# A change to a kernel

A Trainium2 kernel in raw Bass. Each change is traced through the code before it is run; then its result is given, and at the end why.

## The inputs

From the reference program:

~~~python
kernel_name = 'mk_sandwich_d1_jaxref_r8_410b5a'
~~~

The reference program's inputs, by name, type and shape:

~~~text
L0_attn_u: float32 [1, 2048, 128]
L0_attn_w_in: float32 [384, 128]
L0_attn_b_in: float32 [384]
L0_attn_conv_w: float32 [384, 3]
L0_attn_conv_b: float32 [384]
L0_attn_w1: float32 [64, 33]
L0_attn_b1: float32 [64]
L0_attn_w2: float32 [256, 64]
L0_attn_b2: float32 [256]
L0_attn_filt_bias: float32 [2, 128]
L0_attn_filt_decay: float32 [2, 128]
L0_attn_w_out: float32 [128, 128]
L0_attn_b_out: float32 [128]
L0_ffn_wq: float32 [128, 128]
L0_ffn_bq: float32 [128]
L0_ffn_wk: float32 [128, 128]
L0_ffn_bk: float32 [128]
L0_ffn_wv: float32 [128, 128]
L0_ffn_bv: float32 [128]
L0_ffn_wo: float32 [128, 128]
L0_ffn_bo: float32 [128]
L0_ffn_ln1_g: float32 [128]
L0_ffn_ln1_b: float32 [128]
L0_ffn_ln2_g: float32 [128]
L0_ffn_ln2_b: float32 [128]
L0_ffn_wr: float32 [128, 8]
L0_ffn_w1: float32 [8, 128, 512]
L0_ffn_b1: float32 [8, 512]
L0_ffn_w2: float32 [8, 512, 128]
L0_ffn_b2: float32 [8, 128]
~~~

## The kernel

This version passes the check below. Parts that the changes do not touch are left out, as marked.

~~~python
from contextlib import ExitStack
import numpy as np
import concourse.bass as bass
from concourse import mybir
ALU = mybir.AluOpType
ACT = mybir.ActivationFunctionType
# ... lines 7 to 12 stand in the diff
ORDER, EMB, HID = 2, 33, 64
FREQ = 10.0
LN_EPS = 1e-5
BANK = 512
NB = 8
# ... lines 18 to 25 left out
NH, HD = 16, 8
NE, FF = 8, 512
# ... lines 28 to 77 left out
def chain(eng, s):
    count = [0]
    def link(ins):
        count[0] += 1
        ins.then_inc(s, 1)
        eng.wait_ge(s, count[0])
    return link
class Norm:
    def __init__(self, nc, sb, sem, name):
        self.stats = sb(name + "_stats", [P, NT, 6], F32)
        self.mv = sb(name + "_mv", [P, NT, 2], F32)
        self.rstd = sb(name + "_rstd", [P, NT], F32)
# ... lines 90 to 98 stand in the diff
        dve.tensor_scalar(self.rstd[:, :], self.mv[:, :, 1], LN_EPS, None, ALU.add).then_inc(self.var_ready, 1)
    def scalar_sqrt(self, act):
        act.wait_ge(self.var_ready, 1)
        act.activation(self.rstd[:, :], self.rstd[:, :], ACT.Sqrt).then_inc(self.std_ready, 1)
    def vector_apply(self, dve, link, out, x):
# ... lines 104 to 111 left out
class Units:
    def __init__(self):
        self.who, self.base = [], {}
# ... lines 115 to 119 left out
    def taken(self, who, below):
        return sum(x in (who, "B") for x in self.who[:below])
def hyena(nc, a, x1, ident):
# ... lines 123 to 144 left out
    with ExitStack() as ctx:
        def sb(name, shape, dt=F32):
            return ctx.enter_context(nc.sbuf_tensor("hy_" + name, shape, dt))
        def sem(name):
            return ctx.enter_context(nc.semaphore("hy_" + name))
        ps = ctx.enter_context(nc.psum_tensor("hy_ps", [P, NB, BANK], F32))
# ... lines 151 to 172 left out
        w1 = sb("w1", [HID, EMB])
        w2 = sb("w2", [P, 2, HID])
        b1 = sb("b1", [HID, 1])
# ... lines 176 to 199 left out
        pe_unit = sem("pe_unit")
# ... lines 201 to 215 left out
        def taken(eng, below):
            if n := u.taken("A", below):
                eng.wait_ge(act_taken, n)
            if n := u.taken("D", below):
                eng.wait_ge(dve_taken, n)
# ... lines 221 to 224 left out
        block = ctx.enter_context(nc.Block())
# ... lines 226 to 242 left out
        def _(sp):
            for j, v in enumerate(tiles_of(a["u"])):
                sp.dma_start(x1[H1 * j:H1 * j + H1, :, :], v).then_inc(x_loaded, 16)
            sp.wait_ge(tables_loaded, 16 * len(tables))
            sp.dma_start(m_fwd[:, :, :].rearrange("p a b -> p (a b)"), a["c_fwd"]).then_inc(fwd_loaded, 16)
            sp.dma_start(m_inv[:, :, :].rearrange("p a b -> p (a b)"), a["c_inv"][0:P, :]).then_inc(inv_loaded, 16)
            sp.dma_start(m_inv_i[:, :, :].rearrange("p a b -> p (a b)"), a["c_inv"][R:R + P, :]).then_inc(inv_loaded, 16)
            for o in range(ORDER):
                taken(sp, u.number(f"h{o}_spec", 9))
                sp.dma_start(spec_re[R:P, :, :], spec_re[0:R, :, :]).then_inc(spec_copied, 16)
                sp.dma_start(spec_im[0:R, :, :], spec_im[R:P, :, :]).then_inc(spec_copied, 16)
# ... lines 254 to 273 left out
        def take_spec(o, who, take):
            half, spec = (slice(0, R), spec_re) if who == "A" else (slice(R, P), spec_im)
            for n in range(9):
                dst = spec[half, spec_blocks(n), :].rearrange("p a b -> p (a b)")
# ... lines 278 to 292 left out
        def _(pool):
# ... lines 294 to 296 left out
            pool.dma_start(w2_T[HID:HID + 1, :], a["b2"].rearrange("(o d) -> o d", o=1)).then_inc(row_loaded, 16)
# ... lines 298 to 308 left out
            for n in range(8):
                pool.wait_ge(dve_taken, u.taken("D", u.number("filt", n) + 1))
# ... lines 311 to 314 left out
        def _(act):
            for dst, src in small:
                act.dma_start(dst, src).then_inc(small_loaded, 16)
# ... lines 318 to 342 left out
        def _(dve):
# ... lines 344 to 422 left out
        def _(pe):
# ... lines 424 to 490 left out
            for i in range(NT):
                b = start_unit("proj", i)
                edges = {0: 0, NT - 1: 1}
                for k in range(3):
                    lhs = shifted(i, k)
# ... lines 496 to 503 left out
            for o in range(ORDER):
# ... lines 505 to 512 left out
                for n in range(8):
                    taken(pe, u.number(f"v{o}_spec", n + 2))
                    b = start_unit(f"v{o}_back", n)
                    for q in range(4):
                        k1 = 4 * n + q
                        parts = [(0, 0, R), (H1, R, R)] if k1 == 0 else [(k1, 0, P)]
                        for k, at, w in parts:
                            dst = b[:, P * q + at:P * q + at + w]
# ... lines 521 to 550 left out
def attention_operands(nc, a, x1, z, vs, ident, scr):
# ... lines 552 to 556 left out
    with ExitStack() as ctx:
        def sb(name, shape, dt=F32):
            return ctx.enter_context(nc.sbuf_tensor("op_" + name, shape, dt))
        def sem(name):
            return ctx.enter_context(nc.semaphore("op_" + name))
        ps = ctx.enter_context(nc.psum_tensor("op_ps", [P, NB, BANK], F32))
        zn = sb("zn", [P, NT, D])
        h_T = sb("h_T", [P, L])
        w = {n: sb("w" + n, [P, D]) for n in "qkv"}
        bias = {n: sb("bias_" + n, [P, 1]) for n in "qk"}
# ... lines 567 to 573 left out
        loaded = sem("loaded")
        chain_d = sem("chain")
        pe_unit = sem("pe_unit")
        taken = sem("taken")
        zn_ready = sem("zn_ready")
        ones_ready = sem("ones_ready")
        full_ready = sem("full_ready")
# ... lines 581 to 586 left out
        loads = [(w[n][:, :], a["w" + n]) for n in "qkv"]
# ... lines 588 to 591 left out
        block = ctx.enter_context(nc.Block())
        @block.sync
        def _(sp):
            for dst, src in loads:
                sp.dma_start(dst, src).then_inc(loaded, 16)
            for m, n in enumerate("qk"):
                for i, s in enumerate((part1_ready, part2_ready, part3_ready)):
                    sp.wait_ge(s, m + 1)
                    sp.dma_start(scr[n][:, i, :, :], parts[n][i][:, :]).then_inc(stored, 16)
            sp.wait_ge(stored, 96)
        @block.gpsimd
        def _(pool):
            pool.memset(vs[:, :, :, HD:HD + 1], 1.0).then_inc(ones_ready, 1)
        @block.scalar
        def _(act):
            norm_1.scalar_sqrt(act)
            norm_2.scalar_sqrt(act)
            for m, n in enumerate("qk"):
                act.wait_ge(full_ready, m + 1)
                act.activation(parts[n][0][:, :], full[n][:, :], ACT.Copy).then_inc(part1_ready, 1)
                act.wait_ge(rest1_ready, m + 1)
                act.activation(parts[n][1][:, :], full[n][:, :], ACT.Copy).then_inc(part2_ready, 1)
        @block.vector
        def _(dve):
# ... lines 616 to 623 left out
                dve.tensor_scalar(h_T[:, BANK * n:BANK * n + BANK], bank("h_T", n), g1[:, 0:1], be1[:, 0:1],
                                  ALU.mult, ALU.add).then_inc(taken, 1)
            for m, name in enumerate("qk"):
                scale = HD ** -0.5 if name == "q" else 1.0
# ... lines 628 to 649 left out
        def _(pe):
            pe.wait_ge(zn_ready, 1)
            for n in range(4):
                for i in range(4):
                    ins = pe.transpose(bank("h_T", n)[:, P * i:P * i + P], zn[:, 4 * n + i, :], ident[:, :])
                ins.then_inc(pe_unit, 1)
            pe.wait_ge(loaded, 16 * len(loads))
            for name in "qk":
                for n in range(4):
                    pe.wait_ge(taken, n + 1 if name == "q" else 4)
                    pe.matmul(bank(name, n), w[name][:, :], h_T[:, BANK * n:BANK * n + BANK], start=True, stop=True)\
                      .then_inc(pe_unit, 1)
            for n in range(4):
                pe.wait_ge(taken, u.number("v", n) - NB + 1)
                for i in range(4):
                    m = 4 * n + i
                    ins = pe.matmul(bank("v", n)[:, P * i:P * i + P], h_T[:, P * m:P * m + P], w["v"][:, :],
                                    start=True, stop=True)
                ins.then_inc(pe_unit, 1)
PARTS = 3
# ... lines 670 to 672 left out
G = 3
AHEAD = NT + 4
CHUNK = L // BANK
N_STEP = NH * NT
def attention(nc, vs, ident, scr):
    loops = (NH - 1) // G
    assert loops * G == NH - 1
    body = G * NT
    with ExitStack() as ctx:
        def sb(name, shape, dt=F32):
            return ctx.enter_context(nc.sbuf_tensor("at_" + name, shape, dt))
        def sem(name):
            return ctx.enter_context(nc.semaphore("at_" + name))
# ... lines 686 to 718 left out
        block = ctx.enter_context(nc.Block())
        @block.sync
        def _(sp):
            def load(h, b):
                q = scr["q"][bass.ds(h, 1)].rearrange("o a e t -> (o a e) t")
                sp.dma_start(q_op[b][0:ROWS, :],
                             q.rearrange("(o r) t -> o r t", o=1).to_broadcast([PARTS, PARTS * HD, L]))\
                  .then_inc(op_loaded[b], 16)
                for c in range(PARTS):
                    k = scr["k"][bass.ds(h, 1), c:c + 1].rearrange("o a e t -> (o a e) t")
                    sp.dma_start(k_op[b][PARTS * HD * c:PARTS * HD * (c + 1), :],
                                 k.rearrange("(o e) t -> o e t", o=1).to_broadcast([PARTS, HD, L]))\
                      .then_inc(op_loaded[b], 16)
            def neg_rows(h, b):
                sp.wait_ge(neg_T_ready, h + 1)
                sp.dma_start(q_op[b][MROW:MROW + PARTS, :], neg_T[:, :]).then_inc(row_loaded, 16)
            def store(h, b):
                sp.wait_ge(o_taken, h + 2)
# ... lines 737 to 739 left out
            def head(h, r, load_next):
                neg_rows(h + 1, (r + 1) % G)
                sp.wait_ge(score_ready, (h + 1) * (2 * NT))
                if load_next:
                    load(h + G, r)
                elif h == NH - G:
                    sp.nop().then_inc(op_loaded[NH % G], 16 * N_LOAD)
                store(h, r)
            sp.wait_ge(zeroed, 1)
# ... lines 749 to 757 left out
            for b in range(G):
                sp.wait_ge(o_stored[b], 16 * CHUNK * (1 + len(range(b, NH, G))))
        @block.gpsimd
        def _(pool):
            link = chain(pool, pool_chain)
            for b in range(G):
                link(pool.memset(q_op[b][:, :].bitcast(F32), 0.0))
                link(pool.memset(k_op[b][:, :].bitcast(F32), 0.0))
                link(pool.memset(k_op[b][MROW:MROW + PARTS, :], 1.0))
                link(pool.memset(v_op[b][:, :, :], 0.0))
            link(pool.memset(neg_parts[:, :], 0.0))
            link(pool.tensor_copy(ident_b[:, :], ident[:, :]))
            pool.nop().then_inc(zeroed, 1)
            for h in range(G):
                pool.tensor_copy(v_op[h][:, :, 0:HD + 1], vs[:, h, :, :]).then_inc(v_ready, 1)
            with pool.Fori(0, loops - 1) as it:
                for r in range(G):
                    pool.wait_ge(pv_done, it * body + (FREE_PROB + (r + 1) * NT))
                    pool.tensor_copy(v_op[r][:, :, 0:HD + 1], vs[:, bass.ds(it * G + (G + r), 1), :, :]
                                     .rearrange("p o i e -> p (o i) e")).then_inc(v_ready, 1)
            pool.wait_ge(pv_done, FREE_PROB + (NH - G) * NT)
            pool.tensor_copy(v_op[(NH - 1) % G][:, :, 0:HD + 1], vs[:, NH - 1, :, :]).then_inc(v_ready, 1)
        @block.scalar
        def _(act):
# ... lines 782 to 788 left out
            def take_neg(h, first=False):
# ... lines 790 to 792 left out
                act.activation(neg_T[:, :], ps_t[0:PARTS * NT, 0:P], ACT.Copy).then_inc(neg_T_ready, 1)
            def take_out(h, it, r):
                act.wait_ge(pv_done, h * NT + (FREE_PROB + NT))
                act.wait_ge(o_stored[r], it * (16 * CHUNK) + 16 * CHUNK)
                act.activation(o_out[r][:, :], ps_o[:, :], ACT.Copy).then_inc(o_taken, 1)
            act.nop().then_inc(exp_done, FREE_SCORE)
            act.nop().then_inc(o_taken, 1)
            for b in range(G):
                act.nop().then_inc(o_stored[b], 16 * CHUNK)
# ... lines 802 to 814 left out
        def _(dve):
            def maxima(t, n):
                for c in range(CHUNK):
                    dve.wait_ge(max_mm, t * CHUNK + (c + 1))
                    dve.tensor_reduce(maxes[:, n % NT, c:c + 1], ps_m[:, (n * CHUNK + c) % 3, :], AX.X, ALU.max)\
                       .then_inc(max_done, 1)
            def negate(h, first=False):
                dve.wait_ge(max_done, h * (NT * CHUNK) + (FREE_MAX + NT * CHUNK))
# ... lines 823 to 826 left out
                part = [neg_parts[:, NT * i:NT * (i + 1)] for i in range(PARTS)]
                dve.tensor_copy(part[0], neg[:, :]).then_inc(neg_chain, 1)
                dve.wait_ge(neg_chain, h * 4 + 2)
                dve.tensor_tensor(neg[:, :], neg[:, :], part[0], ALU.subtract).then_inc(neg_chain, 1)
                dve.wait_ge(neg_chain, h * 4 + 3)
                dve.tensor_copy(part[1], neg[:, :]).then_inc(neg_chain, 1)
# ... lines 833 to 835 left out
            dve.nop().then_inc(max_done, FREE_MAX)
# ... lines 837 to 848 left out
        def _(pe):
            def scores(s, n, halves=range(2)):
                b, k = n // NT % G, n % NT
                for half in halves:
                    pe.wait_ge(exp_done, s * 2 + (half + 1))
                    for c in range(2):
                        at = BANK * (2 * half + c)
# ... lines 856 to 858 left out
            def max_scores(t, n, it, banks=range(CHUNK)):
                b, i = n // NT % G, n % NT
                if i == 0 and banks[0] == 0:
                    pe.wait_ge(op_loaded[b], (it + n // NT // G + 1) * (16 * N_LOAD))
                for c in banks:
                    pe.wait_ge(max_done, t * CHUNK + (c + 1))
                    pe.matmul(ps_m[:, (n * CHUNK + c) % 3, :], q_op[b][0:MROW, P * i:P * (i + 1)],
                              k_op[b][0:MROW, BANK * c:BANK * (c + 1)], start=True, stop=True).then_inc(max_mm, 1)
# ... lines 867 to 870 left out
            def outputs(s, n, h):
                b, k = n // NT % G, n % NT
                if k == 0:
                    pe.wait_ge(v_ready, h + 1)
                    pe.wait_ge(o_taken, h + 1)
                pe.wait_ge(exp_done, s * 2 + (FREE_SCORE + 2))
                for j in range(CHUNK):
                    ins = pe.matmul(ps_o[32 * j:32 * j + 32, :], v_op[b][:, k, :],
                                    prob[n % 3][:, BANK * j:BANK * (j + 1)], start=(k == 0), stop=(k == NT - 1))
                ins.then_inc(pv_done, 1)
            pe.nop().then_inc(pv_done, FREE_PROB)
# ... lines 882 to 887 left out
            with pe.Fori(0, loops) as it:
                for q in range(body):
                    n = q + 1
                    if n % NT == 0:
                        pe.wait_ge(row_loaded, it * (16 * G) + (n // NT + 1) * 16)
# ... lines 893 to 898 left out
                    max_scores(it * body + m, m, it, [1])
                    if turned:
                        pe.wait_ge(neg_T_ready, it * G + (q // NT + 2))
                    scores(it * body + n, n, [1])
                    max_scores(it * body + m, m, it, [2, 3])
                    outputs(it * body + q, q, it * G + q // NT)
            for s in range(loops * body + 1, N_STEP):
# ... lines 906 to 912 stand in the diff
        def sem(name):
            return ctx.enter_context(nc.semaphore("ao_" + name))
        ps = ctx.enter_context(nc.psum_tensor("ao_ps", [P, NB, BANK], F32))
        o_T = sb("o_T", [P, L])
        sums = sb("sums", [P, L])
        wo = sb("wo", [P, D])
        bo = sb("bo", [P, D])
        g2 = sb("g2", [P, 1])
        be2 = sb("be2", [P, 1])
        zn = sb("zn2", [P, NT, D])
        norm_3 = Norm(nc, sb, sem, "norm_3")
        loaded = sem("loaded")
        heads_loaded = sem("heads_loaded")
        chain_d = sem("chain")
# ... lines 927 to 933 stand in the diff
        block = ctx.enter_context(nc.Block())
        @block.sync
        def _(sp):
            sp.dma_start(sums[:, :], scr["o"][:, HD:HD + 1, :].to_broadcast([NH, HD, L])).then_inc(heads_loaded, 16)
# ... lines 938 to 946 stand in the diff
            dve.wait_ge(loaded, 16 * len(loads))
            dve.tensor_tensor(z[:, :, :], z[:, :, :],
                              bo[:, :].rearrange("p (o d) -> p o d", o=1).to_broadcast([P, NT, D]), ALU.add)
            dve.wait_ge(heads_loaded, 32)
            for n in range(4):
                c = slice(BANK * n, BANK * n + BANK)
                link(dve.reciprocal(sums[:, c], sums[:, c]))
                dve.tensor_tensor(o_T[:, c], o_T[:, c], sums[:, c], ALU.mult).then_inc(o_ready, 1)
            for n in range(4):
                dve.wait_ge(pe_unit, n + 1)
                ins = dve.tensor_tensor(z[:, 4 * n:4 * n + 4, :], ps[:, n, :].rearrange("p (i d) -> p i d", d=D),
                                        z[:, 4 * n:4 * n + 4, :], ALU.add)
            link(ins)
            norm_3.vector_stats(dve, link, z)
            norm_3.vector_apply(dve, link, zn, z).then_inc(zn_ready, 1)
# ... lines 962 to 968 stand in the diff
                pe.wait_ge(o_ready, n + 1)
                if n == 0:
                    pe.wait_ge(loaded, 16 * len(loads))
                for i in range(4):
                    m = 4 * n + i
                    ins = pe.matmul(ps[:, n, P * i:P * i + P], o_T[:, P * m:P * m + P], wo[:, :], start=True, stop=True)
                ins.then_inc(pe_unit, 1)
            pe.wait_ge(zn_ready, 1)
            for n in range(4):
                for i in range(4):
# ... lines 979 to 988 stand in the diff
        def sem(name):
            return ctx.enter_context(nc.semaphore("ex_" + name))
# ... lines 991 to 999 stand in the diff
        b2 = sb("b2_rows", [NE, D])
        wr = sb("wr", [P, NE])
        order = sb("order", [P, 3, P])
        ones = sb("ones_p", [P, P])
        rank = sb("rank", [P, NE])
        logits = sb("logits", [P, NT, NE])
        masked = sb("masked", [P, NT, NE])
        probs = sb("probs", [P, NT, NE])
        cand = sb("cand", [P, NT, NE])
        peak = sb("peak", [P, NT])
        chosen = sb("chosen", [P, NT, 2, NE])
        upto = [sb(f"upto{b}", [P, NT, 2 * NE]) for b in range(2)]
        before = sb("before_tile", [P, NT, 2 * NE])
        kept = sb("kept", [P, NT, 2, NE])
        part = sb("part", [P, NT, 2, NE])
# ... lines 1015 to 1028 stand in the diff
        b1_e_ready = sem("b1_e_ready")
        logits_mm = sem("logits_mm")
        shifted_ready = sem("shifted_ready")
        exp_ready = sem("router_exp_ready")
# ... lines 1033 to 1071 stand in the diff
            link(pool.memset(ones[:, :], 1.0))
# ... lines 1073 to 1082 stand in the diff
            def bias_of(e, b):
                act.activation(b1_e[b][:, :], b1_T[:, bass.ds(e * FT, FT)], ACT.Copy).then_inc(b1_e_ready, 1)
                act.wait_ge(b1_e_ready, e + 1)
            def hidden(s, n, e):
                b = n // CHUNK % 2
                if n % CHUNK == 0:
                    bias_of(e, b)
                for f in range(FT):
# ... lines 1091 to 1104 stand in the diff
        def _(dve):
            link = chain(dve, chain_d)
            wide = lambda v: v.rearrange("p (i o) -> p i o", o=1).to_broadcast([P, NT, NE])
            rank_b = rank[:, :].rearrange("p (o e) -> p o e", o=1).to_broadcast([P, NT, NE])
            def choose(values, w):
                link(dve.tensor_reduce(peak[:, :], values[:, :, :], AX.X, ALU.max))
                link(dve.tensor_tensor(cand[:, :, :], values[:, :, :], wide(peak[:, :]), ALU.is_ge))
# ... lines 1112 to 1117 left out
            dve.tensor_tensor(cand[:, :, :], logits[:, :, :], wide(peak[:, :]), ALU.subtract).then_inc(shifted_ready, 1)
            dve.wait_ge(exp_ready, 1)
# ... lines 1120 to 1134 left out
            dve.tensor_tensor(before[:, :, :], now, chosen[:, :, :, :].rearrange("p i w e -> p i (w e)"),
                              ALU.subtract).then_inc(counts_ready, 1)
# ... lines 1137 to 1140 left out
            for w in range(2):
                ins = dve.tensor_tensor(part[:, :, w, :], kept[:, :, w, :], probs[:, :, :], ALU.mult)
            link(ins)
            link(dve.tensor_reduce(share[:, :, :].rearrange("p i w -> p (i w)"),
                                   part[:, :, :, :].rearrange("p i w e -> p (i w) e"), AX.X, ALU.add))
            link(dve.tensor_tensor(total[:, :], share[:, :, 0], share[:, :, 1], ALU.add))
            link(dve.tensor_scalar(total[:, :], total[:, :], float(np.finfo(np.float32).eps), None, ALU.max))
# ... lines 1148 to 1212 stand in the diff
            last = upto[(NT.bit_length() - 2) % 2][:, NT - 1:NT, :]
            cnt = ps_r[:, 0, 0:NT * w]
            pe.matmul(cnt, order[:, 0, :], last.to_broadcast([P, NT, w]), start=True, stop=False)
            pe.matmul(cnt, order[:, 1, :], before[:, :, :], start=False, stop=False)
            pe.matmul(cnt.rearrange("p (i w) -> p i w", w=w)[:, :, NE:w], ones[:, :],
# ... lines 1218 to 1250 stand in the diff
            vs = att.enter_context(nc.sbuf_tensor("vs", [P, NH, NT, HD + 1], F32))
# ... lines 1252 to 1259 stand in the diff
    from concourse import mybir as _mybir
    from concourse.bass_utils import run_bass_kernel_spmd as _run
    nc = _bacc.Bacc("TRN2", target_bir_lowering=False, num_devices=1)
    arrays, a = {}, {"attn": {}, "ffn": {}, "const": {}}
    named = [(k, _np.ascontiguousarray(v)) for k, v in inputs.items()] + list(shape_constants().items())
# ... lines 1265 to 1274 left out
~~~

## The check

Each version is built for the chip and then run in the instruction-level simulator with its race detector on. The run must end, and the outputs must be finite and agree with the reference within bounds. A version can fail by a data race, a semaphore race, a deadlock, NaN or inf, wrong values, a read of memory that it has not written, or a refusal by the build. The simulator fills memory that was never written with NaN and refuses most reads of bytes that still belong to an earlier tile.

## Change 1, to the kernel above

~~~diff
--- before.py
+++ after.py
@@ -7,6 +7,7 @@
 AX = mybir.AxisListType
 F32 = mybir.dt.float32
 BF16 = mybir.dt.bfloat16
+F32R = mybir.dt.float32r
 P = 128
 L, D = 2048, 128
 NT = L // P
@@ -90,9 +91,13 @@
         self.var_ready = sem(name + "_var_ready")
         self.std_ready = sem(name + "_std_ready")
     def vector_stats(self, dve, link, x):
-        for i in range(NT):
+        link(self.vector_stats_of(dve, x, range(NT)))
+        self.vector_var(dve, link)
+    def vector_stats_of(self, dve, x, tiles):
+        for i in tiles:
             ins = dve.bn_stats(self.stats[:, i, :], x[:, i, :])
-        link(ins)
+        return ins
+    def vector_var(self, dve, link):
         for i in range(NT):
             ins = dve.bn_aggr(self.mv[:, i, :], self.stats[:, i, :])
         link(ins)
@@ -906,7 +911,7 @@
                 scores(s, s)
                 outputs(s - 1, s - 1, NH - 1)
             outputs(N_STEP - 1, N_STEP - 1, NH - 1)
-def attention_output(nc, a, z, h_T, ident, scr):
+def attention_output(nc, a, z, h_T, h_part, ew, ident, scr):
     with ExitStack() as ctx:
         def sb(name, shape, dt=F32):
             return ctx.enter_context(nc.sbuf_tensor("ao_" + name, shape, dt))
@@ -927,7 +932,10 @@
         o_ready = sem("o_ready")
         pe_unit = sem("pe_unit")
         zn_ready = sem("zn2_ready")
-        taken = sem("taken")
+        hi_ready = sem("hi_ready")
+        full_ready = sem("full_ready")
+        w_loaded = [sem(f"w_loaded{b}") for b in range(2)]
+        w_hi_ready = sem("w_hi_ready")
         col = lambda v: v.rearrange("(p o) -> p o", o=1)
         loads = [(wo[:, :], a["wo"]), (bo[:, :], bcast_rows(a["bo"], P)), (g2[:, :], col(a["ln2_g"])),
                  (be2[:, :], col(a["ln2_b"]))]
@@ -938,9 +946,23 @@
             sp.dma_start(o_T[:, :], scr["o"][:, 0:HD, :]).then_inc(heads_loaded, 16)
             for dst, src in loads:
                 sp.dma_start(dst, src).then_inc(loaded, 16)
+            for e in range(2):
+                ew.load(sp, a, e, e, w_loaded[e])
+        @block.gpsimd
+        def _(pool):
+            for e in range(2):
+                pool.wait_ge(w_hi_ready, e + 1)
+                ew.pool_lo(pool, e)
         @block.scalar
         def _(act):
+            for e in range(2):
+                act.wait_ge(w_loaded[e], 32)
+                ew.scalar_hi(act, e).then_inc(w_hi_ready, 1)
             norm_3.scalar_sqrt(act)
+            for n in range(4):
+                c = slice(BANK * n, BANK * n + BANK)
+                act.wait_ge(full_ready, n + 1)
+                act.activation(h_part["hi"][:, c], h_T[:, c], ACT.Copy).then_inc(hi_ready, 1)
         @block.vector
         def _(dve):
             link = chain(dve, chain_d)
@@ -962,7 +984,12 @@
             for n in range(4):
                 dve.wait_ge(pe_unit, 4 + n + 1)
                 dve.tensor_scalar(h_T[:, BANK * n:BANK * n + BANK], ps[:, 4 + n, :], g2[:, 0:1], be2[:, 0:1],
-                                  ALU.mult, ALU.add).then_inc(taken, 1)
+                                  ALU.mult, ALU.add).then_inc(full_ready, 1)
+            for n in range(4):
+                c = slice(BANK * n, BANK * n + BANK)
+                dve.wait_ge(full_ready, n + 1)
+                dve.wait_ge(hi_ready, n + 1)
+                dve.tensor_tensor(h_part["lo"][:, c], h_T[:, c], h_part["hi"][:, c].bitcast(F32), ALU.subtract)
         @block.tensor
         def _(pe):
             for n in range(4):
@@ -979,10 +1006,32 @@
                     ins = pe.transpose(ps[:, 4 + n, P * i:P * i + P], zn[:, 4 * n + i, :], ident[:, :])
                 ins.then_inc(pe_unit, 1)
 FT = FF // P
-def experts(nc, a, x1, z, h_T, ident, out):
+W_PARTS = ("hi", "lo")
+class ExpertWeights:
+    def __init__(self, nc, ctx):
+        def sb(name, shape, dt=F32):
+            return ctx.enter_context(nc.sbuf_tensor("ew_" + name, shape, dt))
+        self.w1 = [sb(f"w1_{b}", [P, FF]) for b in range(2)]
+        self.w2 = [sb(f"w2_{b}", [P, FT, D]) for b in range(2)]
+        self.w1_part = [{p: sb(f"w1_{p}{b}", [P, FF], F32R) for p in W_PARTS} for b in range(2)]
+        self.w2_part = [{p: sb(f"w2_{p}{b}", [P, FT, D], F32R) for p in W_PARTS} for b in range(2)]
+    def load(self, sp, a, e, b, loaded):
+        w1 = a["w1"][bass.ds(e, 1)].rearrange("o p f -> (o p) f")
+        w2 = a["w2"].rearrange("e (f p) d -> e p f d", p=P)[bass.ds(e, 1)].rearrange("o p f d -> (o p) f d")
+        sp.dma_start(self.w1[b][:, :], w1).then_inc(loaded, 16)
+        sp.dma_start(self.w2[b][:, :, :], w2).then_inc(loaded, 16)
+    def scalar_hi(self, act, b):
+        act.activation(self.w1_part[b]["hi"][:, :], self.w1[b][:, :], ACT.Copy)
+        return act.activation(self.w2_part[b]["hi"][:, :, :], self.w2[b][:, :, :], ACT.Copy)
+    def pool_lo(self, pool, b):
+        pool.tensor_tensor(self.w1_part[b]["lo"][:, :], self.w1[b][:, :], self.w1_part[b]["hi"][:, :].bitcast(F32),
+                           ALU.subtract)
+        return pool.tensor_tensor(self.w2_part[b]["lo"][:, :, :], self.w2[b][:, :, :],
+                                  self.w2_part[b]["hi"][:, :, :].bitcast(F32), ALU.subtract)
+def experts(nc, a, x1, z, h_T, h_part, ew, ident, scr, out):
     steps = NE * CHUNK
     body = 2 * CHUNK
-    loops = NE // 2 - 1
+    loops = (NE - 2) // 2
     with ExitStack() as ctx:
         def sb(name, shape, dt=F32):
             return ctx.enter_context(nc.sbuf_tensor("ex_" + name, shape, dt))
@@ -991,9 +1040,13 @@
         ps_h = ctx.enter_context(nc.psum_tensor("ps_h", [P, FT, BANK], F32))
         ps_y = ctx.enter_context(nc.psum_tensor("ps_y", [P, 2, BANK], F32))
         ps_r = ctx.enter_context(nc.psum_tensor("ps_r", [P, 2, BANK], F32))
-        w1 = [sb(f"ew1_{b}", [P, FF]) for b in range(2)]
-        w2 = [sb(f"ew2_{b}", [P, FT, D]) for b in range(2)]
         hid = [[sb(f"hid{b}_{f}", [P, BANK]) for f in range(FT)] for b in range(2)]
+        hid_hi = [[sb(f"hid_hi{b}_{f}", [P, BANK], F32R) for f in range(FT)] for b in range(2)]
+        hid_lo = [[sb(f"hid_lo{b}_{f}", [P, BANK], F32R) for f in range(FT)] for b in range(2)]
+        y_0 = sb("y_0", [P, L])
+        y_gated = [sb(f"y_gated{b}", [P, BANK]) for b in range(2)]
+        y_T = sb("y_T", [P, L])
+        gate_b = [sb(f"gate_b{b}", [P, L]) for b in range(2)]
         b1_rows = sb("b1_rows", [NE * FT, P])
         b1_T = sb("b1_T", [P, NE * FT])
         b1_e = [sb(f"b1_e{b}", [P, FT]) for b in range(2)]
@@ -1015,14 +1068,14 @@
         share = sb("share", [P, NT, 2])
         total = sb("total", [P, NT])
         gate = sb("gate", [P, NE, NT])
-        gate_e = [sb(f"gate_e{b}", [P, NT]) for b in range(2)]
         gate_T = sb("gate_T", [NE, L])
         norm_4 = Norm(nc, sb, sem, "norm_4")
         loaded = sem("loaded")
         w_loaded = [sem(f"w_loaded{b}") for b in range(2)]
+        w_hi_ready = sem("w_hi_ready")
+        w_split = sem("w_split")
         consts = sem("consts")
         pool_chain = sem("pool_chain")
-        rank_chain = sem("rank_chain")
         chain_d = sem("chain")
         b1_turned = sem("b1_turned")
         b1_ready = sem("b1_ready")
@@ -1033,39 +1086,56 @@
         counts_ready = sem("counts_ready")
         count_mm = sem("count_mm")
         gate_ready = sem("gate_ready")
-        gate_e_ready = sem("gate_e_ready")
         gate_turned = sem("gate_turned")
         gate_T_ready = sem("gate_T_ready")
+        gate_stored = sem("gate_stored")
+        gate_loaded = [sem(f"gate_loaded{b}") for b in range(2)]
         bias_mm = sem("bias_mm")
+        bias_added = sem("bias_added")
         hid_mm = sem("hid_mm")
-        hid_ready = sem("hid_ready")
+        hi_ready = sem("hi_ready")
+        lo_ready = sem("lo_ready")
         y_mm = sem("y_mm")
         y_taken = sem("y_taken")
+        y_added = sem("y_added")
+        y_turned = sem("y_turned")
         out_ready = sem("out_ready")
         out_stored = sem("out_stored")
         block = ctx.enter_context(nc.Block())
-        w1_v = a["w1"]
-        w2_v = a["w2"].rearrange("e (f p) d -> e p f d", p=P)
         @block.sync
         def _(sp):
-            def load(e, b):
-                sp.dma_start(w1[b][:, :], w1_v[bass.ds(e, 1)].rearrange("o p f -> (o p) f")).then_inc(w_loaded[b], 16)
-                sp.dma_start(w2[b][:, :, :], w2_v[bass.ds(e, 1)].rearrange("o p f d -> (o p) f d"))\
-                  .then_inc(w_loaded[b], 16)
-            loads = [(b1_rows[:, :], a["b1"].rearrange("e (f p) -> (e f) p", p=P)), (wr[:, :], a["wr"]),
+            loads = [(wr[:, :], a["wr"]), (b1_rows[:, :], a["b1"].rearrange("e (f p) -> (e f) p", p=P)),
                      (order[:, :, :].rearrange("p k q -> p (k q)"), a["c_before"]), (b2[:, :], a["b2"])]
             for dst, src in loads:
                 sp.dma_start(dst, src).then_inc(loaded, 16)
-            load(0, 0)
-            load(1, 1)
-            with sp.Fori(0, loops) as it:
+            for e in (2, 3):
+                ew.load(sp, a, e, e % 2, w_loaded[e % 2])
+            def load_gates(e, b):
+                sp.dma_start(gate_b[b][:, :], scr["gate"][bass.ds(e, 1), :].to_broadcast([P, L]))\
+                  .then_inc(gate_loaded[b], 16)
+            sp.wait_ge(gate_T_ready, CHUNK)
+            sp.dma_start(scr["gate"][:, :], gate_T[:, :]).then_inc(gate_stored, 16)
+            sp.wait_ge(gate_stored, 16)
+            load_gates(0, 0)
+            load_gates(1, 1)
+            def after(it, b):
+                sp.wait_ge(y_taken, it * body + (b + 1) * CHUNK)
+                sp.wait_ge(y_added, it * body + (b + 1) * CHUNK)
+                load_gates(it * 2 + (2 + b), b)
+            with sp.Fori(0, loops - 1) as it:
                 for b in range(2):
-                    sp.wait_ge(y_mm, it * body + CHUNK * (b + 1))
-                    load(it * 2 + (b + 2), b)
+                    after(it, b)
+                    sp.wait_ge(w_split, it * 2 + (b + 1))
+                    ew.load(sp, a, it * 2 + (4 + b), b, w_loaded[b])
+            for b in range(2):
+                after(loops - 1, b)
             sp.wait_ge(out_ready, 1)
             for j, v in enumerate(tiles_of(out)):
                 sp.dma_start(v, x1[H1 * j:H1 * j + H1, :, :]).then_inc(out_stored, 16)
             sp.wait_ge(out_stored, 16 * NJ)
+        def split(eng, n, f):
+            return eng.tensor_tensor(hid_lo[n % 2][f][:, :], hid[n % 2][f][:, :],
+                                     hid_hi[n % 2][f][:, :].bitcast(F32), ALU.subtract)
         @block.gpsimd
         def _(pool):
             link = chain(pool, pool_chain)
@@ -1073,10 +1143,16 @@
             for e in range(NE):
                 link(pool.memset(rank[:, e:e + 1], float(NE - e)))
             pool.nop().then_inc(consts, 1)
+            for s in range(CHUNK):
+                for f in range(FT):
+                    pool.wait_ge(hi_ready, s * FT + f + 1)
+                    split(pool, s, f).then_inc(lo_ready, 1)
+            with pool.Fori(0, loops) as it:
+                for b in range(2):
+                    pool.wait_ge(w_hi_ready, it * 2 + (b + 1))
+                    ew.pool_lo(pool, b).then_inc(w_split, 1)
         @block.scalar
         def _(act):
-            act.wait_ge(shifted_ready, 1)
-            act.activation(probs[:, :, :], cand[:, :, :], ACT.Exp).then_inc(exp_ready, 1)
             act.wait_ge(b1_turned, 1)
             act.activation(b1_T[:, :], ps_r[:, 1, 0:NE * FT], ACT.Copy).then_inc(b1_ready, 1)
             act.wait_ge(b1_ready, 1)
@@ -1091,14 +1167,27 @@
                     act.wait_ge(hid_mm, s * FT + (f + 1))
                     if f == 0 and not (isinstance(s, int) and s < 2):
                         act.wait_ge(y_mm, s - 1)
-                    act.activation(hid[n % 2][f][:, :], ps_h[:, f, :], ACT.Relu, bias=b1_e[b][:, f:f + 1])\
-                       .then_inc(hid_ready, 1)
+                    act.activation(hid[n % 2][f][:, :], ps_h[:, f, :], ACT.Relu, bias=b1_e[b][:, f:f + 1])
+                    act.activation(hid_hi[n % 2][f][:, :], ps_h[:, f, :], ACT.Relu, bias=b1_e[b][:, f:f + 1])\
+                       .then_inc(hi_ready, 1)
+            def keep_y_0(s):
+                act.wait_ge(y_mm, s + 1)
+                act.activation(y_0[:, BANK * s:BANK * s + BANK], ps_y[:, s % 2, :], ACT.Copy).then_inc(y_taken, 1)
             hidden(0, 0, 0)
-            hidden(1, 1, 0)
+            act.wait_ge(shifted_ready, 1)
+            act.activation(probs[:, :, :], cand[:, :, :], ACT.Exp).then_inc(exp_ready, 1)
+            for s in range(1, CHUNK + 1):
+                hidden(s, s, s // CHUNK)
+                keep_y_0(s - 1)
             with act.Fori(0, loops) as it:
-                for q in range(2, body + 2):
-                    hidden(it * body + q, q, it * 2 + q // CHUNK)
-            for s in range(loops * body + 2, steps):
+                for q in range(body):
+                    n = q + CHUNK + 1
+                    if n % CHUNK == 1:
+                        act.wait_ge(y_mm, it * body + (n - 1))
+                        act.wait_ge(w_loaded[(n // CHUNK + 1) % 2], it * 32 + 32)
+                        ew.scalar_hi(act, (n // CHUNK + 1) % 2).then_inc(w_hi_ready, 1)
+                    hidden(it * body + n, n, it * 2 + n // CHUNK)
+            for s in range(loops * body + CHUNK + 1, steps):
                 hidden(s, s, s // CHUNK)
             norm_4.scalar_sqrt(act)
         @block.vector
@@ -1148,65 +1237,127 @@
             link(dve.reciprocal(total[:, :], total[:, :]))
             link(dve.tensor_scalar(total[:, :], total[:, :], KEEP, None, ALU.mult))
             link(dve.tensor_tensor(part[:, :, 0, :], part[:, :, 0, :], part[:, :, 1, :], ALU.add))
-            link(dve.tensor_tensor(gate[:, :, :].rearrange("p e i -> p i e"), part[:, :, 0, :], wide(total[:, :]),
-                                   ALU.mult))
-            dve.nop().then_inc(gate_ready, 1)
-            dve.nop().then_inc(y_taken, 2)
-            def outputs(s, n, e):
-                b = n // CHUNK % 2
-                if n % CHUNK == 0:
-                    dve.tensor_copy(gate_e[b][:, :], gate[:, bass.ds(e, 1), :].rearrange("p o i -> p (o i)"))\
-                       .then_inc(gate_e_ready, 1)
-                    dve.wait_ge(gate_e_ready, e + 1)
-                dve.wait_ge(y_mm, s + 1)
-                dve.wait_ge(y_taken, s + 2)
-                for i in range(4):
-                    m = 4 * (n % CHUNK) + i
-                    ins = dve.scalar_tensor_tensor(out=z[:, m, :], in0=ps_y[:, n % 2, P * i:P * i + P],
-                                                   scalar=gate_e[b][:, m:m + 1], in1=z[:, m, :],
-                                                   op0=ALU.mult, op1=ALU.add)
-                ins.then_inc(y_taken, 1)
-            with dve.Fori(0, loops + 1) as it:
-                for q in range(body):
-                    outputs(it * body + q, q, it * 2 + q // CHUNK)
-            for n in range(4):
+            dve.tensor_tensor(gate[:, :, :].rearrange("p e i -> p i e"), part[:, :, 0, :], wide(total[:, :]),
+                              ALU.mult).then_inc(gate_ready, 1)
+            for n in range(CHUNK):
                 dve.wait_ge(gate_turned, n + 1)
                 dve.tensor_copy(gate_T[:, BANK * n:BANK * n + BANK], ps_r[0:NE, n % 2, :]).then_inc(gate_T_ready, 1)
-            dve.wait_ge(y_taken, steps + 2)
-            for n in range(4):
+            def lows(s, n, tiles):
+                for f in tiles:
+                    dve.wait_ge(hi_ready, s * FT + (f + 1))
+                    if f == 0:
+                        dve.wait_ge(y_mm, s - 1)
+                    split(dve, n, f).then_inc(lo_ready, 1)
+            def add_bias(n):
                 dve.wait_ge(bias_mm, n + 1)
-                ins = dve.tensor_tensor(z[:, 4 * n:4 * n + 4, :], ps_h[:, n, :].rearrange("p (i d) -> p i d", d=D),
-                                        z[:, 4 * n:4 * n + 4, :], ALU.add)
-            link(ins)
-            norm_4.vector_stats(dve, link, z)
+                return dve.tensor_tensor(z[:, 4 * n:4 * n + 4, :], ps_r[:, n % 2, :].rearrange("p (i d) -> p i d", d=D),
+                                         z[:, 4 * n:4 * n + 4, :], ALU.add).then_inc(bias_added, 1)
+            def gated(s, n):
+                b, c = n // CHUNK % 2, n % CHUNK
+                if c == 0:
+                    k = n // CHUNK
+                    dve.wait_ge(gate_loaded[b], (s - c) * 2 + (16 if b == 0 else 8))
+                dve.wait_ge(y_mm, s + 1)
+                dve.tensor_tensor(y_gated[n % 2][:, :], ps_y[:, n % 2, :], gate_b[b][:, BANK * c:BANK * c + BANK],
+                                  ALU.mult).then_inc(y_taken, 1)
+            def summed(s, n):
+                c = slice(BANK * (n % CHUNK), BANK * (n % CHUNK) + BANK)
+                dve.wait_ge(y_taken, s + 1)
+                dve.wait_ge(y_added, s - (CHUNK - 1))
+                return dve.tensor_tensor(y_T[:, c], y_T[:, c], y_gated[n % 2][:, :], ALU.add).then_inc(y_added, 1)
+            for n in range(2):
+                add_bias(n)
+            lows(CHUNK, CHUNK, range(FT))
+            dve.wait_ge(gate_loaded[0], 16)
+            for c in range(CHUNK):
+                dve.wait_ge(y_taken, c + 1)
+                at = slice(BANK * c, BANK * c + BANK)
+                dve.tensor_tensor(y_T[:, at], y_0[:, at], gate_b[0][:, at], ALU.mult).then_inc(y_added, 1)
+            with dve.Fori(0, loops) as it:
+                for q in range(body):
+                    n = q + CHUNK
+                    s = it * body + n
+                    gated(s, n)
+                    lows(s + 1, n + 1, [0])
+                    summed(s, n)
+                    lows(s + 1, n + 1, range(1, FT))
+            for n in range(2, CHUNK):
+                add_bias(n)
+            last = steps - 1
+            for s in range(steps - CHUNK, last):
+                gated(s, s)
+                lows(s + 1, s + 1, [0])
+                summed(s, s)
+                lows(s + 1, s + 1, range(1, FT))
+            def from_turned(n):
+                dve.wait_ge(y_turned, n + 1)
+                dve.wait_ge(bias_added, CHUNK)
+                return dve.tensor_tensor(z[:, 4 * n:4 * n + 4, :], ps_h[:, n, :].rearrange("p (i d) -> p i d", d=D),
+                                         z[:, 4 * n:4 * n + 4, :], ALU.add)
+            from_turned(0)
+            link(from_turned(1))
+            norm_4.vector_stats_of(dve, z, range(0, NT // 2))
+            gated(last, last)
+            summed(last, last)
+            from_turned(2)
+            link(from_turned(3))
+            link(norm_4.vector_stats_of(dve, z, range(NT // 2, NT)))
+            norm_4.vector_var(dve, link)
             link(norm_4.vector_apply(dve, link, z, z))
             dve.tensor_tensor(x1[:, :, :], x1[:, :, :], z[:, :, :], ALU.add).then_inc(out_ready, 1)
         @block.tensor
         def _(pe):
-            def hidden(s, n, it):
+            def products(dst, terms):
+                for i, (lhs, rhs) in enumerate(terms):
+                    ins = pe.matmul(dst, lhs, rhs, start=(i == 0), stop=(i == len(terms) - 1))
+                return ins
+            def hidden(s, n):
                 b, c = n // CHUNK % 2, n % CHUNK
-                if c == 0:
-                    pe.wait_ge(w_loaded[b], (it + n // body + 1) * 32)
                 for f in range(FT):
                     if not (isinstance(s, int) and s == 0):
-                        pe.wait_ge(hid_ready, (s - 1) * FT + (f + 1))
-                    pe.matmul(ps_h[:, f, :], w1[b][:, P * f:P * f + P], h_T[:, BANK * c:BANK * c + BANK],
-                              start=True, stop=True).then_inc(hid_mm, 1)
+                        pe.wait_ge(hi_ready, (s - 1) * FT + (f + 1))
+                    w = {p: ew.w1_part[b][p][:, P * f:P * f + P] for p in W_PARTS}
+                    h = {p: h_part[p][:, BANK * c:BANK * c + BANK] for p in W_PARTS}
+                    products(ps_h[:, f, :], [(w["hi"], h["hi"]), (w["hi"], h["lo"]), (w["lo"], h["hi"])])\
+                        .then_inc(hid_mm, 1)
             def second(s, n):
                 b = n // CHUNK % 2
-                pe.wait_ge(hid_ready, s * FT + FT)
-                pe.wait_ge(y_taken, s + 1)
+                dst = ps_y[:, n % 2, :]
+                w = ew.w2_part[b]
+                pe.wait_ge(hi_ready, s * FT + FT)
+                if not (isinstance(s, int) and s < 2):
+                    pe.wait_ge(y_taken, s - 1)
+                for f in range(FT):
+                    for p in W_PARTS:
+                        pe.matmul(dst, w[p][:, f, :], hid_hi[n % 2][f][:, :], start=(f == 0 and p == "hi"), stop=False)
+                for f in range(FT):
+                    pe.wait_ge(lo_ready, s * FT + (f + 1))
+                    ins = pe.matmul(dst, w["hi"][:, f, :], hid_lo[n % 2][f][:, :], start=False, stop=(f == FT - 1))
+                ins.then_inc(y_mm, 1)
+            def turn_gates(n):
+                if n >= 2:
+                    pe.wait_ge(gate_T_ready, n - 1)
                 for i in range(4):
-                    for f in range(FT):
-                        ins = pe.matmul(ps_y[:, n % 2, P * i:P * i + P], hid[n % 2][f][:, P * i:P * i + P],
-                                        w2[b][:, f, :], start=(f == 0), stop=(f == FT - 1))
-                ins.then_inc(y_mm, 1)
+                    ins = pe.transpose(ps_r[0:NE, n % 2, P * i:P * i + P], gate[:, :, 4 * n + i], ident[:, :])
+                ins.then_inc(gate_turned, 1)
+            def biases(n):
+                if n >= 2:
+                    pe.wait_ge(bias_added, n - 1)
+                pe.wait_ge(gate_T_ready, CHUNK)
+                for i in range(4):
+                    m = 4 * n + i
+                    ins = pe.matmul(ps_r[:, n % 2, P * i:P * i + P], gate_T[:, P * m:P * m + P], b2[:, :],
+                                    start=True, stop=True)
+                ins.then_inc(bias_mm, 1)
             pe.wait_ge(loaded, 64)
             for i in range(NT):
                 ins = pe.matmul(ps_r[:, 0, NE * i:NE * i + NE], h_T[:, P * i:P * i + P], wr[:, :], start=True, stop=True)
             ins.then_inc(logits_mm, 1)
             pe.transpose(ps_r[:, 1, 0:NE * FT], b1_rows[:, :], ident[0:NE * FT, 0:NE * FT]).then_inc(b1_turned, 1)
-            hidden(0, 0, 0)
+            hidden(0, 0)
+            for s in range(2):
+                hidden(s + 1, s + 1)
+                second(s, s)
             pe.wait_ge(counts_ready, 1)
             pe.wait_ge(consts, 1)
             w = 2 * NE
@@ -1218,33 +1369,47 @@
                       last[:, :, 0:NE].to_broadcast([P, NT, NE]), start=False, stop=False, skip_group_check=True)
             pe.matmul(cnt, order[:, 2, :], chosen[:, :, :, :].rearrange("p i w e -> p (i w e)"), start=False,
                       stop=True).then_inc(count_mm, 1)
+            hidden(3, 3)
+            second(2, 2)
+            pe.wait_ge(gate_ready, 1)
+            for n in range(CHUNK):
+                turn_gates(n)
+            hidden(4, 4)
+            second(3, 3)
+            for n in range(2):
+                biases(n)
             with pe.Fori(0, loops) as it:
                 for q in range(body):
-                    hidden(it * body + (q + 1), q + 1, it)
-                    second(it * body + q, q)
-            for s in range(loops * body, steps):
-                if s + 1 < steps:
-                    hidden(s + 1, s + 1, 0)
+                    n = q + CHUNK
+                    s = it * body + n
+                    if (n + 1) % CHUNK == 0:
+                        pe.wait_ge(w_split, it * 2 + (n + 1) // CHUNK - 1)
+                    hidden(s + 1, n + 1)
+                    second(s, n)
+            for n in range(2, CHUNK):
+                biases(n)
+            for s in range(steps - CHUNK, steps - 1):
+                hidden(s + 1, s + 1)
                 second(s, s)
-            pe.wait_ge(gate_ready, 1)
-            for n in range(4):
-                if n >= 2:
-                    pe.wait_ge(gate_T_ready, n - 1)
-                for i in range(4):
-                    ins = pe.transpose(ps_r[0:NE, n % 2, P * i:P * i + P], gate[:, :, 4 * n + i], ident[:, :])
-                ins.then_inc(gate_turned, 1)
-            for n in range(4):
-                pe.wait_ge(gate_T_ready, n + 1)
+            def turn_y(n):
+                pe.wait_ge(y_added, steps - CHUNK + n + 1)
+                pe.wait_ge(hi_ready, steps * FT)
                 for i in range(4):
                     m = 4 * n + i
-                    ins = pe.matmul(ps_h[:, n, P * i:P * i + P], gate_T[:, P * m:P * m + P], b2[:, :], start=True, stop=True)
-                ins.then_inc(bias_mm, 1)
+                    ins = pe.transpose(ps_h[:, n, P * i:P * i + P], y_T[:, P * m:P * m + P], ident[:, :])
+                ins.then_inc(y_turned, 1)
+            for n in range(2):
+                turn_y(n)
+            second(steps - 1, steps - 1)
+            for n in range(2, CHUNK):
+                turn_y(n)
 def hyena_moe_layer(nc, a, out):
     with ExitStack() as ctx:
         x1 = ctx.enter_context(nc.sbuf_tensor("x1", [P, NT, D], F32))
         ident = ctx.enter_context(nc.sbuf_tensor("ident", [P, P], F32))
         scr = {n: nc.dram_tensor("scr_" + n, (NH, PARTS, HD, L), BF16).ap() for n in "qk"}
         scr["o"] = nc.dram_tensor("scr_o", (NH, HD + 1, L), F32).ap()
+        scr["gate"] = nc.dram_tensor("scr_gate", (NE, L), F32).ap()
         hyena(nc, a["attn"] | a["const"], x1, ident)
         z = ctx.enter_context(nc.sbuf_tensor("z", [P, NT, D], F32))
         with ExitStack() as att:
@@ -1252,8 +1417,10 @@
             attention_operands(nc, a["ffn"], x1, z, vs, ident, scr)
             attention(nc, vs, ident, scr)
         h_T = ctx.enter_context(nc.sbuf_tensor("h_T2", [P, L], F32))
-        attention_output(nc, a["ffn"], z, h_T, ident, scr)
-        experts(nc, a["ffn"] | a["const"], x1, z, h_T, ident, out)
+        h_part = {p: ctx.enter_context(nc.sbuf_tensor("h_T2_" + p, [P, L], F32R)) for p in W_PARTS}
+        ew = ExpertWeights(nc, ctx)
+        attention_output(nc, a["ffn"], z, h_T, h_part, ew, ident, scr)
+        experts(nc, a["ffn"] | a["const"], x1, z, h_T, h_part, ew, ident, scr, out)
 def kernel(**inputs):
     import numpy as _np
     import concourse.bacc as _bacc
~~~

### Trace

1. The diff, hunk by hunk.
- `F32R` is added.
- `Norm.vector_stats` is split into `vector_stats_of` and `vector_var`.
- `attention_output` drops `taken`. It adds `hi_ready`, `full_ready`, `w_loaded[2]`, `w_hi_ready`, weight loads for experts 0 and 1, and the hi/lo splits of weights and `h_T`.
- `ExpertWeights` adds `ew_w1_*`, `ew_w2_*` and their F32R parts.
- `experts` gets new buffers `hid_hi`, `hid_lo`, `y_0`, `y_gated`, `y_T`, `gate_b`, new semaphores, and `loops` = (8-2)//2 = 3.
- SP stages gates through `scr["gate"]`. Pool splits steps 0 to 3, then the weights. ACT writes two Relu outputs. DVE does gating and summing in transposed layout. PE runs three-term products, with biases in `ps_r` and final transposes in `ps_h`.
- The caller allocates `h_part` and `ew`.

2. Norm. Does the split lose a wait? `vector_stats` links the last `bn_stats`, then `vector_var` does the aggregation, as before. In `experts`, tiles 0..7 go unlinked and tiles 8..15 are linked before `vector_var`. The link on the last one covers the earlier ones on the same queue; the Trainium skill gives VectorE as strict FIFO. Closed.

3. `attention_output`. ACT waits `w_loaded[e]` ≥ 32, both DMAs in full. Pool waits `w_hi_ready` ≥ e+1 before `pool_lo`. DVE increments `full_ready` per chunk, ACT waits n+1 and writes hi, and DVE waits `hi_ready` n+1 before lo. PE never waited on the removed `taken`. The trailing Pool and DVE writes are read only in the next Block.

4. Space in `experts`, per partition. Outer: `x1` 8K, `z` 8K, `h_T` 8K, `h_part` 16K, `ew` 8K raw + 16K parts, `ident` 0.5K, about 64.5K. Inner: hid/hi/lo 48K, `y_0` 8K, `y_T` 8K, `y_gated` 4K, `gate_b` 16K, `gate_T` 8K, router pieces about 13K. The total is near 170K, against about 208K. PSUM stays at 4+2+2 = 8 banks.

5. Weight rotation, body 8. ACT at n=5 waits `y_mm` ≥ it*8+4 and `w_loaded[0]` ≥ it*32+32, then rewrites hi[0]; at n=9, `y_mm` ≥ it*8+8 and `w_loaded[1]`.
- it=0: `y_mm` 4 means hidden(0..3) and second(0..3) are finished, so expert 0's hi and lo are free. Pool follows on `w_hi_ready` 1 and gives `w_split` 1.
- PE waits `w_split` at n=7 with 8//4-1 = 1, before hidden(8), and at n=11 with 2, before hidden(12).
- it=2: values 5 and 6 precede hidden(24) and hidden(28). Experts 2..7 match.
- SP reloads raw buffer b only after `w_split` ≥ it*2+b+1, with e = 4,5 then 6,7. ACT's third wait is 96 = three loads of 32. The hi[0] rewrite at it=1 waits on a load issued after `w_split` 1, so Pool's read of old hi[0] is over.

6. Could that cycle deadlock? ACT at n=9 needs `y_mm` 8, from second(7), which PE issues after hidden(8). hidden(8) needs `w_split` 1 (ACT at n=5, already past) and `hi_ready` 29..32 (ACT hidden(7)). ACT hidden(8) needs `y_mm` 7 and hidden(8)'s products. second(7) needs `lo_ready` 32 from DVE `lows(7)` and `y_taken` 6. None needs ACT beyond n=8. Closed.

7. `lo_ready` has two incrementers: Pool for 1..16, DVE from 17. Can DVE's split of step 4 count toward PE's wait for 13..16 in second(3)? `lows(4)` alone waits `hi_ready` 17 and `y_mm` 3, both possible before Pool ends step 3. But DVE first runs `add_bias(0)`, waiting `bias_mm` 1, and PE issues `biases(0)` after `second(3, 3)`, whose last waits are `lo_ready` 13..16. PE matmuls complete in program order by the skill's tensor engine page. So DVE's first increment follows 16. That placement closes it.

8. `y_taken` has the same shape: ACT gives 1..4 in `keep_y_0`, DVE from 5. DVE waits `y_taken` 1..4 in the `y_0` multiply before the loop, so its own come later. PE second(s) waits s-1, freeing bank s%2 from step s-2: s=2 waits 1, s=31 waits 30. Good.

9. Hidden buffers, parity n%2. ACT step s waits `y_mm` ≥ s-1, meaning second(s-2) is finished; that had waited for all lo parts of s-2, so `hid`, `hid_hi` and `hid_lo` are free. Pool's split at step 2 waits `hi_ready` 9, after ACT saw `y_mm` 1. `hid` carries no increment, but the next ACT instruction does, and ScalarE is strict FIFO. PE rewrites `ps_h[f]` only after `hi_ready` (s-1)*4+f+1, which follows both Relu reads.

10. Prelude. PE runs hidden 0, 1, second 0, hidden 2, second 1, then waits `counts_ready`. ACT runs hidden(0), then Exp after `shifted_ready`; DVE needs only logits for that. hidden(1) follows, so PE moves. PE then does hidden 3, second 2, and waits `gate_ready`, which DVE reaches through `count_mm`, already issued. ACT's keep/hidden alternation needs `y_mm` 1, 2, 3, 4 in order, each available.

11. `ps_r`. `turn_gates(n)` for n=2,3 waits `gate_T_ready` 1,2. `biases(0..1)` wait 4. Later `biases(2)` and `biases(3)` wait `bias_added` 1 and 2. Bank 1's earlier `b1_T` read precedes `hi_ready` increments that PE has waited on. DVE `add_bias(2)` comes after its loop, and PE reaches `biases(2)` after second(27), whose lows are done in DVE's s=26 trip.

12. Gates. `gated` waits (s-c)*2+16 for b=0, +8 for b=1: s=4 gives 16, s=8 gives 32, s=12 gives 32, s=24 gives 64, s=28 gives 64. Each buffer gets four loads (0,2,4,6 and 1,3,5,7), 64 in all. SP reloads buffer 0 after `y_taken` 4 and `y_added` 4, which covers the first `y_T` multiply. The final two trips load gates 6 and 7 at `y_taken` 20 and 24, ahead of use. Only one load per `gate_loaded[b]` is in flight. The DRAM store is complete at `gate_stored` 16 before the first load.

13. Sums. `summed(s)` waits `y_added` ≥ s-3: s=4 waits 1 (chunk 0 initialised), s=31 waits 28. `y_taken` s+1 covers the fresh `y_gated`. Its reuse two steps later is write-after-read on DVE, ordered because `summed(s+1)` waits `y_taken` s+2, the increment of `gated(s+1)`, which is issued after `summed(s)`.

14. Tail. PE `turn_y(0)` and `turn_y(1)` wait `y_added` 29 and 30 and `hi_ready` 128, so ACT has left `ps_h`. DVE issues `summed(30)`, then waits `y_turned` 1, 2, then `gated(31)` on `y_mm` 32. PE places second(31) after `turn_y(1)`, then `turn_y(2)` and `turn_y(3)` on 31 and 32. No cycle.

15. Values and legality. second computes w2.T @ hid = [D, tokens]; gate rows lie along tokens and the final transpose restores [token, D]. Only the lo·lo term is dropped, and the router still uses full `h_T`. All operands of the split matmuls are F32R and the outputs fp32 PSUM. The Pool operands are SBUF. Whether the builder limits F32R outputs on Pool, the Trainium skill does not say.

16. Weighing. No step ended in a fault. The riskiest access is the shared `lo_ready` handover, closed by `dve.wait_ge(bias_mm, n + 1)` preceding `lows(CHUNK, CHUNK, range(FT))`. The residual risk is an F32R builder rule or unseen lines. The forecast is a pass.

Verdict before the run: it passes the check (chance of passing: 84 in 100).

### Result

The version passed the check.

## Why change 1 passed

A near version failed with a data race:

~~~text
PsumBankConflict: PSUM bank conflict (core 0): Activation READ(ao_ps) and the earlier DVE READ(ao_ps) both use PSUM bank 4, partitions 0-31, and nothing orders them: the earlier instruction is DVE instruction #1568 and engine Activation is only synchronized with DVE instructions through #1567.
[cut]
~~~

From that version to this one:

~~~diff
--- before.py
+++ after.py
@@ -961,7 +961,7 @@
             norm_3.scalar_sqrt(act)
             for n in range(4):
-                act.wait_ge(pe_unit, 4 + n + 1)
-                act.activation(h_part["hi"][:, BANK * n:BANK * n + BANK], ps[:, 4 + n, :], ACT.Identity,
-                               bias=be2[:, 0:1], scale=g2[:, 0:1]).then_inc(hi_ready, 1)
+                c = slice(BANK * n, BANK * n + BANK)
+                act.wait_ge(full_ready, n + 1)
+                act.activation(h_part["hi"][:, c], h_T[:, c], ACT.Copy).then_inc(hi_ready, 1)
         @block.vector
         def _(dve):
~~~

In `attention_output`, DVE and ACT both need the transposed activations that PE leaves in `ps[:, 4 + n, :]`. DVE alone reads that bank, and its `tensor_scalar` carries `.then_inc(full_ready, 1)`. ACT runs `act.wait_ge(full_ready, n + 1)` and then copies `h_T[:, c]`, which is SBUF, into `h_part["hi"]`. Only one engine reads each bank, and the wait also orders the `h_T` write before the copy.

The near version had ACT wait only on `pe_unit` at `4 + n + 1`, the value DVE also waits for, and read `ps[:, 4 + n, :]` itself. Both engines were released together. At n = 0 the bank is 4, as the message says: Activation READ against DVE READ, with ACT synchronized only through #1567. DVE #1568 is likely the `tensor_scalar` for n = 0.

The deciding rule is that two engines may not access one PSUM bank and quadrant unordered, reads against reads included. The message enforces it, and the Trainium skill's PSUM page measures it as a hardware collision on trn2. The near version on a chip: not run.

In `experts` the same care holds: both Relu reads of `ps_h` are on ACT, and DVE's `split` reads only `hid` and `hid_hi` in SBUF.

The trace in hindsight. The forecast was right. Step 3 holds the deciding line: "ACT waits n+1 and writes hi". It records the `full_ready` order but never asks which engines read `ps` banks 4 to 7, so the read against read risk is closed only by implication; step 16 ranks the `lo_ready` handover instead. Recounted: `w_split` 1 to 6, `gate_loaded` 64, `y_added` 29 to 32 and `lo_ready` 16 all agree with the code. Step 10 rests on left-out DVE lines for what precedes `shifted_ready`. Step 15 left open whether Pool may write F32R; the result settles that for the build and the simulator.

To carry over. When a change gives a second engine a value that another engine is taking out of PSUM, list every reader of that bank and quadrant; a shared wait on PE does not order two readers there, so chain one after the other or let the second read the SBUF copy.
